# A change to a kernel

A Trainium2 kernel in raw Bass. Each change is traced through the code before it is run; then its result is given, and at the end why.

## The inputs

From the reference program:

~~~python
kernel_name = 'mk_xattn_ffn_d1_seqx_r8_81d914'
~~~

The reference program's inputs, by name, type and shape:

~~~text
x: float32 [8, 56, 128]
ctx_1024: float32 [8, 1500, 128]
mask_BxS_ik0: int32 [8, 56]
L0_xattn_Wq: float32 [128, 1024]
L0_xattn_Wkv: float32 [128, 2048]
L0_xattn_Wout: float32 [1024, 128]
L0_xattn_bout: float32 [128]
L0_ffn_w1: float32 [8, 128, 512]
L0_ffn_b1: float32 [8, 512]
L0_ffn_w2: float32 [8, 512, 128]
L0_ffn_b2: float32 [8, 128]
~~~

## The kernel

This version passes the check below. Parts that the changes do not touch are left out, as marked.

~~~python
from contextlib import ExitStack
import concourse.bass as bass
from concourse import mybir
F32 = mybir.dt.float32
F32R = mybir.dt.float32r
I32 = mybir.dt.int32
ALU = mybir.AluOpType
ACT = mybir.ActivationFunctionType
AX = mybir.AxisListType
HEADS = 16
DIM_HEAD = 64
SCALE = DIM_HEAD ** -0.5
MASK_NEG = 1000000.0
LN_EPS = 1e-5
GELU_CUBIC = 0.044715
GELU_SLOPE = 2.0 * (2.0 / 3.141592653589793) ** 0.5
P = 128
class Batch:
    def __init__(self, i, off):
        self.i, self.off, self.parity = i, off, off % 2
    def at(self, c, k):
        if self.i is None:
            return c * self.off + k
        return self.i * (2 * c) + (c * self.off + k)
    def at_every_other(self, c, k):
        if self.i is None:
            return c * (self.off // 2) + k
        return self.i * c + (c * (self.off // 2) + k)
    def later(self, n):
        return Batch(self.i, self.off + n)
    def pick(self, t):
        return t[:, self.off, :] if self.i is None else t[:, bass.ds(self.at(1, 0), 1), :].rearrange("p a q -> p (a q)")
class Tally:
    def __init__(self, per_round, rounds):
        self.per_round, self.rounds, self.n, self.i, self.start = per_round, rounds, 0, None, 0
    def enter(self, i):
        self.i, self.start = i, self.n
    def leave(self):
        assert self.n - self.start == self.per_round, (self.n - self.start, self.per_round)
        self.i, self.n = None, self.start + self.per_round * self.rounds
    def value(self, n=None):
        n = self.n if n is None else n
        return n if self.i is None else self.i * self.per_round + n
    def add(self):
        self.n += 1
        return self.value()
def wait(eng, sem, value):
    if not isinstance(value, int) or value > 0:
        eng.wait_ge(sem, value)
def xattn_ffn(nc, x_pairs, ctx, ctx_t, mask_q, wq_t, wk_t, wv_t, w_out, b_out, w1, b1_t, w2, b2, out):
    B, N, D = out.shape
    M = ctx.shape[1]
    E, _, FF = w1.shape
    TM = 12
    MT = M // TM
    Q = HEADS * N
    QT = Q // P
    CH = Q // 2
    KM = 3
    MC = M // KM
    PAIRS = B // 2
    ROUNDS = PAIRS - 1
    FT = FF // P
    HP = HEADS // 2
    TOK = 64
    RING = 6
    assert D == P and MT * TM == M and QT * P == Q and MC * KM == M and E == B and TM % RING == 0
    CTXT_LO_AT, QK_LO_AT = [2, 6, 7], [2, 3]
    REFINE_AT, ATT_N_AT, Z_AT = (3, 3), (4, 3), (6, 2)
    QK_HI_AT = (0, 0)
    CTXT_HI_AT = [(0, 1), (0, 2), (1, 0)]
    MAX_AT = [
        [(1, 1), (1, 2), (2, 0), (2, 1), (2, 2), (3, 2), (4, 0), (4, 2), (5, 0), (5, 2), (6, 0),
         (6, 1), (6, 2), (7, 0), (8, 0), (8, 2), (9, 0), (9, 1), (9, 2), (10, 1), (10, 2)],
        [(1, 1), (1, 2), (2, 0), (2, 1), (2, 2), (3, 2), (4, 0), (4, 2), (5, 0), (5, 2), (6, 0),
         (6, 2), (7, 0), (7, 1), (8, 0), (8, 1), (8, 2), (9, 1), (9, 2), (10, 1), (10, 2)],
    ]
    SUM_AT, Y_AT, ZT_AT, HID_AT, OUT_AT = (3, 0), (5, 2), (7, 2), (8, 1), (11, 2)
    SUM_DRAINED = (3, 2)
    FOLD_AT = [(3, 0), (3, 1), (3, 2), (4, 0)]
    SHIFT_AT = (0, 1)
    SEEDED = TM - 2
    assert all(len(m) == QT * KM and SHIFT_AT < m[0] for m in MAX_AT)
    FIRST_JOBS = 2 + 2 * QT * KM + 2 + 4
    ROUND_JOBS = 2 * (QT * KM + 2 + 2) + 4
    with ExitStack() as stack:
        def sb(name, shape, dt=F32):
            return stack.enter_context(nc.sbuf_tensor(name, shape, dt))
        def sem(name):
            return stack.enter_context(nc.semaphore(name))
# ... lines 91 to 94 left out
        qk = sb("qk", [P, B, Q])
        qk_hi = sb("qk_hi", [P, 2, Q], F32R)
        qk_lo = sb("qk_lo", [P, 2, Q], F32R)
        ex = sb("ex", [P, RING, Q])
        ex_sum = sb("ex_sum", [P, 2, Q])
        shift_diag = sb("shift_diag", [P, QT, P], F32R)
        shift_row = sb("shift_row", [P, Q])
        chunk_max = sb("chunk_max", [P, KM, QT])
        row_max = sb("row_max", [P, 3, QT])
        att = sb("att", [P, Q])
        log_sum = sb("log_sum", [P, Q])
        inv_sum = sb("inv_sum", [P, Q])
        att_n = sb("att_n", [P, HEADS, P])
# ... lines 108 to 140 left out
        ps_s = stack.enter_context(nc.psum_tensor("ps_s", [P, 2, 2, 512], F32))
        ps_a = stack.enter_context(nc.psum_tensor("ps_a", [P, 2, 512], F32))
        ps_x = stack.enter_context(nc.psum_tensor("ps_x", [P, 2, 512], F32))
# ... lines 144 to 149 left out
        later_filled, later_drained = sem("later_filled"), sem("later_drained")
        xn_ready, qk_filled, qk_drained = sem("xn_ready"), sem("qk_filled"), sem("qk_drained")
        ctxt_hi_ready, ctxt_lo_ready = sem("ctxt_hi_ready"), sem("ctxt_lo_ready")
        qk_hi_ready, qk_lo_ready = sem("qk_hi_ready"), sem("qk_lo_ready")
        shift_ready, seeded = sem("shift_ready"), sem("seeded")
        scores_ready, ex_ready = sem("scores_ready"), sem("ex_ready")
        ex_summed, pv_done, att_ready = sem("ex_summed"), sem("pv_done"), sem("att_ready")
        job_ready, job_free = sem("job_ready"), sem("job_free")
        inv_ready, att_n_ready = sem("inv_ready"), sem("att_n_ready")
        var_ready, rstd_ready, z_ready = sem("var_ready"), sem("rstd_ready"), sem("z_ready")
        gelu_in_ready, gelu_exp_ready, gelu_ready = sem("gelu_in_ready"), sem("gelu_exp_ready"), sem("gelu_ready")
        gelu_capped, sigmoid_ready = sem("gelu_capped"), sem("sigmoid_ready")
        vec_step, act_step = sem("vec_step"), sem("act_step")
        block = stack.enter_context(nc.Block())
        def half(t):
            return t.rearrange("p (c q) -> p c q", c=2)
        def folded_heads(w, n):
            return w[:, :, :].rearrange("p (j r) d -> p r j d", r=2)[:, n % 2, 4 * (n // 2):4 * (n // 2) + 4, :]
        def tokens_of(first, end):
            return xn_t[:, first:end, :].rearrange("p i (e n) -> p (i e) n", e=2)[:, :, 0:N]
        def later_bank(h):
            return ps_a[:, h % 2, 0:(B - 2) * N].rearrange("p (b n) -> p b n", n=N)
        def new_jobs():
            return Tally(ROUND_JOBS, ROUNDS)
        @block.sync
        def _(sp):
# ... lines 176 to 179 left out
            def load_batch(b):
                n = b.at(1, 0)
                wait(sp, ctxt_lo_ready, b.at(KM, 0))
                sp.dma_start(ctxt_raw[:, :], ctx_t[bass.ds(n, 1), :, :].rearrange("a d m -> d (a m)")).then_inc(ctxt_in, 16)
                wait(sp, pv_done, b.at(TM, -TM))
                sp.dma_start(ctx_sb[0:MT, b.parity, :, :], ctx[bass.ds(n, 1), :, :].rearrange("a (t p) d -> p (a t) d", t=TM)).then_inc(ctx_in[b.parity], 16)
            def load_experts(i):
                sp.dma_start(w1_sb[:, :, :], w1[bass.ds(i * 2, 2), :, :].rearrange("e d f -> d e f")).then_inc(ffn_in, 16)
                for e in range(2):
                    sp.dma_start(w2_sb[:, e, :, :], w2[bass.ds(i * 2 + e, 1), :, :].rearrange("a (t p) d -> p (a t) d", p=P)).then_inc(ffn_in, 16)
            def store_batch(i, e):
                sp.dma_start(out[bass.ds(i * 2 + e, 1), :, :].rearrange("a n d -> (a n) d"),
                             out_sb[TOK * e:TOK * e + N, :]).then_inc(out_stored, 16)
            def store_pair(i, drained):
                sp.wait_ge(job_free, drained)
                for e in range(2):
                    store_batch(i, e)
                sp.wait_ge(out_stored, i * 32 + 32)
# ... lines 198 to 209 left out
                load_batch(Batch(i, 4))
                store_pair(i, i * ROUND_JOBS + FIRST_JOBS + ROUND_JOBS)
                load_experts(i + 1)
            load_batch(Batch(None, B - 1))
            store_pair(ROUNDS - 1, FIRST_JOBS + ROUNDS * ROUND_JOBS)
            load_experts(ROUNDS)
            for e, drained in enumerate((2 + 2 + 4, 2 + 2 + 4 + 2 + 4)):
                sp.wait_ge(job_free, FIRST_JOBS + ROUNDS * ROUND_JOBS + drained)
                store_batch(ROUNDS, e)
            sp.wait_ge(out_stored, 32 * PAIRS)
        @block.tensor
        def _(pe):
            jobs = new_jobs()
            def job():
                wait(pe, job_free, jobs.value(jobs.n - 1))
                bank = jobs.n % 2
                jobs.add()
                return ps_x[:, bank, :]
            def fold(bank, raw, n):
                j0, r = 4 * (n // 2), n % 2
                for j in range(j0, j0 + 4):
                    mm = nc.tensor.matmul(bank[:, (j - j0) * P:(j - j0 + 1) * P],
                                          raw[64 * r:64 * r + 64, 0, j, :], raw[64 * r:64 * r + 64, 1, j, :],
                                          start=True, stop=True)
                return mm
            def fold_qk(n):
                wait(pe, fold_drained, n - 1)
                pe.wait_ge(wqk_in[n // 2], 32)
                fold(ps_a[:, n % 2, :], wqk_raw, n).then_inc(fold_filled, 1)
            def fold_vo_job(n):
                bank = job()
                if n == 0:
                    pe.wait_ge(wvo_in, 32)
                fold(bank, wvo_raw, n).then_inc(job_ready, 1)
            def queries(bank, j):
                for k in range(4):
                    mm = nc.tensor.matmul(bank[:, k * 2 * N:(k + 1) * 2 * N].rearrange("p (b n) -> p b n", n=N),
                                          w_qk[:, 4 * j + k, :], tokens_of(0, 1), start=True, stop=True)
                mm.then_inc(qk_filled, 1)
            def later_queries(h):
                wait(pe, later_drained, h - 1)
                nc.tensor.matmul(later_bank(h), w_qk[:, h, :], tokens_of(1, PAIRS), start=True, stop=True).then_inc(later_filled, 1)
            def scores(b, t, between):
                u = b.parity
                seed = t >= 2
                if seed:
                    pe.wait_ge(seeded, b.at(SEEDED, t - 1))
                else:
                    wait(pe, ex_ready, b.at(TM, t - 1))
                if t == 0:
                    if b.i is None and b.off == 0:
                        pe.wait_ge(qk_drained, HEADS // 4)
                    pe.wait_ge(ctxt_lo_ready, b.at(KM, KM))
                    pe.wait_ge(qk_lo_ready, b.at(2, 2))
                rows = slice(t * MT, (t + 1) * MT)
                chunks = [slice(c * CH, (c + 1) * CH) for c in range(2)]
                dst = [ps_s[0:MT, t % 2, c, 0:CH] for c in range(2)]
                for n, (a, q) in enumerate([(ctxt_hi, qk_hi), (ctxt_hi, qk_lo), (ctxt_lo, qk_hi)]):
                    if n == 2:
                        between()
                    for c in range(2):
                        mm = nc.tensor.matmul(dst[c], a[:, u, rows], q[:, u, chunks[c]], start=(n == 0 and not seed),
                                              stop=(n == 2 and seed), skip_group_check=seed)
                if not seed:
                    pe.wait_ge(shift_ready, b.at(1, 1))
                    for c in range(2):
                        mm = shift_rows(dst[c], MT, c, start=False)
                mm.then_inc(scores_ready, 1)
            def shift_rows(dst, rows, c, start):
                diag = shift_diag[:, :, :].rearrange("p t q -> p (t q)")
                return nc.tensor.matmul(dst, ones_r[:, 0:rows], diag[:, c * CH:(c + 1) * CH], start=start, stop=True)
            def probs_ctx(b, t, between=None):
                u = b.parity
                pe.wait_ge(ex_ready, b.at(TM, t + 1))
                if t == 0:
                    pe.wait_ge(ctx_in[b.parity], b.at_every_other(16, 16))
                    wait(pe, att_ready, b.at(1, 0))
                    if b.i is None and b.off == 0:
                        pe.wait_ge(later_drained, HEADS)
                for c in range(2):
                    if c == 1 and between is not None:
                        between()
                    mm = nc.tensor.matmul(ps_a[:, c, 0:CH], ctx_sb[0:MT, u, t, :], ex[0:MT, t % RING, c * CH:(c + 1) * CH],
                                          start=(t == 0), stop=(t == TM - 1))
                mm.then_inc(pv_done, 1)
            def max_job(b, k, t):
                bank = job()
                u = b.parity
                nc.tensor.matmul(bank[:, 0:MC], qk_hi[:, u, t * P:(t + 1) * P], ctxt_hi[:, u, k * MC:(k + 1) * MC],
                                 start=True, stop=True).then_inc(job_ready, 1)
            def sum_jobs(b):
                pe.wait_ge(ex_summed, b.at(TM - 1, TM - 1))
                for c in range(2):
                    nc.tensor.matmul(job()[:, 0:CH], ones[0:MT, :], ex_sum[0:MT, b.parity, c * CH:(c + 1) * CH],
                                     start=True, stop=True).then_inc(job_ready, 1)
            def y_job(pair):
                bank = job()
                for h in range(HEADS):
                    if h == 0:
                        pe.wait_ge(att_n_ready, 1 + (pair.at_pair(1, 2) if pair.half is None else B - 1 + pair.half))
                    if h == HP and pair.half == 1:
                        pe.wait_ge(att_n_ready, 1 + B + 1)
                    mm = nc.tensor.matmul(bank[pair.tokens(), 0:D], att_n[:, h, pair.tokens()], w_vo[:, h, :],
                                          start=(h == 0), stop=(h == HEADS - 1))
                mm.then_inc(job_ready, 1)
            zt_drained = [None]
            def zt_job(pair):
                bank = job()
                pe.wait_ge(z_ready, pair.at_pair(1))
                tokens = pair.tokens()
                nc.tensor.transpose(bank[:, tokens], z[tokens, :], ident[tokens, tokens]).then_inc(job_ready, 1)
                zt_drained[0] = jobs.value()
            def hidden_job(pair):
                bank = job()
                pe.wait_ge(job_free, zt_drained[0])
                pe.wait_ge(ffn_in, pair.at_pair(1, 48))
                for e in pair.experts():
# ... lines 327 to 331 left out
            def out_job(pair):
                bank = job()
                pe.wait_ge(gelu_ready, pair.at_pair(1))
                for e in pair.experts():
                    for f in range(FT):
                        mm = nc.tensor.matmul(bank[e * TOK:(e + 1) * TOK, 0:D], hid[:, e * FT + f, :], w2_sb[:, e, f, :],
                                              start=(f == 0), stop=(f == FT - 1))
                mm.then_inc(job_ready, 1)
            def iteration(b, prepare=True, pair=None):
                def jobs_at(at):
                    if at == SHIFT_AT:
                        for c in range(2):
                            shift_rows(job()[:, 0:CH], P, c, start=True).then_inc(job_ready, 1)
                    if b.off == 0 and at in FOLD_AT:
                        fold_vo_job(FOLD_AT.index(at))
                    if b.off > 0 and at == SUM_AT:
                        sum_jobs(b.later(-1))
                    if prepare and at in MAX_AT[b.parity]:
                        k, t = divmod(MAX_AT[b.parity].index(at), QT)
                        if t == 0:
                            pe.wait_ge(ctxt_hi_ready, b.later(1).at(KM, k + 1))
                        if (k, t) == (0, 0):
                            pe.wait_ge(qk_hi_ready, b.later(1).at(1, 0))
                        max_job(b.later(1), k, t)
                    if pair is not None:
                        for place, do in ((Y_AT, y_job), (ZT_AT, zt_job), (HID_AT, hidden_job), (OUT_AT, out_job)):
                            if at == place:
                                do(pair)
                for t in range(TM):
                    scores(b, t, lambda: jobs_at((t, 0)))
                    jobs_at((t, 1))
                    if t >= 2:
                        probs_ctx(b, t - 2, lambda: jobs_at((t, 2)))
                    elif b.off > 0:
                        probs_ctx(b.later(-1), TM - 2 + t, lambda: jobs_at((t, 2)))
                    else:
                        jobs_at((t, 2))
            def xnt_job(first, end, step):
                bank = job()
                pe.wait_ge(xn_ready, step)
                for i in range(first, end):
                    mm = nc.tensor.transpose(bank[:, (i - first) * P:(i - first + 1) * P], xn_tok[:, i, :], ident[:, :])
                mm.then_inc(job_ready, 1)
            def keep_clock(n):
                for _ in range(n):
                    nc.tensor.matmul(ps_s[:, 1, 1, 0:P], ones[:, :], ones[:, :], start=True, stop=True)
# ... lines 378 to 383 left out
            xnt_job(0, 1, 1)
            pe.wait_ge(job_free, jobs.value())
            maxima = 0
            def next_max():
                nonlocal maxima
                t, k = divmod(maxima, KM)
                pe.wait_ge(qk_drained, -(-(t + 1) * P // (4 * N)))
                pe.wait_ge(ctxt_hi_ready, k + 1)
                max_job(first, k, t)
                maxima += 1
            def first_queries(j):
                if j % 2 == 0:
                    pe.wait_ge(fold_drained, j + 2)
                queries(ps_s[:, j // 2, j % 2, :], j)
# ... lines 398 to 405 left out
            for j in (2, 3):
                first_queries(j)
                next_max()
            pe.wait_ge(job_free, xnt_jobs)
            for h in range(HEADS):
                next_max()
# ... lines 412 to 433 left out
        def _(act):
            jobs = new_jobs()
            steps = Tally(2 * 2 + 1 + 1, ROUNDS)
            def exponentials(b, t):
                slot = t % RING
                src = ps_s[0:MT, t % 2, :, 0:CH]
                act.wait_ge(scores_ready, b.at(TM, t + 1))
                wait(act, pv_done, b.at(TM, t - RING + 1))
                wait(act, ex_summed, b.at(TM - 1, max(t - RING, 1)) if t >= RING else b.at(TM - 1, t - RING + 1))
                nc.scalar.activation(half(ex[0:MT, slot, :]), src, ACT.Exp, scale=SCALE).then_inc(ex_ready, 1)
            def seed(b, t):
                act.wait_ge(ex_ready, b.at(TM, t - 1))
                if t == 2:
                    act.wait_ge(job_free, jobs.value())
                nc.scalar.copy(ps_s[0:MT, t % 2, :, 0:CH], half(shift_row[0:MT, :])).then_inc(seeded, 1)
            def att_out(b):
                act.wait_ge(pv_done, b.at(TM, TM))
                act.wait_ge(att_n_ready, b.at(1, 1))
                nc.scalar.copy(half(att[:, :]), ps_a[:, :, 0:CH]).then_inc(att_ready, 1)
            def inverse_sums(b):
                act.wait_ge(att_n_ready, b.at(1, 1))
                logs = []
                def logarithm(c):
                    n = jobs.n
                    jobs.add()
                    act.wait_ge(job_ready, jobs.value(n + 1))
                    nc.scalar.activation(log_sum[:, c * CH:(c + 1) * CH], ps_x[:, n % 2, 0:CH], ACT.Ln).then_inc(act_step, 1)
                    logs.append(steps.add())
                def inverse(c):
                    cols = slice(c * CH, (c + 1) * CH)
                    act.wait_ge(act_step, logs[c])
                    nc.scalar.activation(inv_sum[:, cols], log_sum[:, cols], ACT.Exp, scale=-1.0).then_inc(inv_ready, 1)
                logarithm(0)
                if b.off == B - 1:
                    inverse(0)
                    logarithm(1)
                else:
                    logarithm(1)
                    inverse(0)
                inverse(1)
            def inverse_std(rows, first, end, value):
                act.wait_ge(var_ready, value)
                nc.scalar.activation(logv[rows, first:end], veps[rows, first:end], ACT.Ln).then_inc(act_step, 1)
                act.wait_ge(act_step, steps.add())
                nc.scalar.activation(rstd0[rows, first:end], logv[rows, first:end], ACT.Exp, scale=-0.5).then_inc(rstd_ready, 1)
            def gelu_exp(pair):
                act.wait_ge(gelu_in_ready, pair.at_pair(1))
                g = pair.tokens(2 * FT)
                nc.scalar.activation(hid_e[:, g, :], hid_u[:, g, :], ACT.Exp, scale=-GELU_SLOPE).then_inc(gelu_exp_ready, 1)
            def gelu_sigmoid(pair):
                act.wait_ge(gelu_capped, pair.at_pair(1))
                g = pair.tokens(2 * FT)
                nc.scalar.activation(hid_e[:, g, :], hid_u[:, g, :], ACT.Ln, bias=1.0).then_inc(act_step, 1)
                act.wait_ge(act_step, steps.add())
                nc.scalar.activation(hid_u[:, g, :], hid_e[:, g, :], ACT.Exp, scale=-1.0).then_inc(sigmoid_ready, 1)
            def iteration(b, prepare=True, pair=None):
                for t in range(TM):
                    if t == 0:
                        jobs.n += 2
                    if t == SUM_AT[0] and b.off > 0:
                        jobs.n += sum(at < SUM_AT for at in MAX_AT[b.parity]) if prepare else 0
                        inverse_sums(b.later(-1))
                        jobs.n += sum(at > SUM_AT for at in MAX_AT[b.parity]) if prepare else 0
                        jobs.n += 4 if pair is not None else 0
                    if pair is not None:
                        if t == Y_AT[0] + 1:
                            inverse_std(pair.tokens(), 0, 1, pair.at_pair(3))
                        if t == HID_AT[0] + 2:
                            gelu_exp(pair)
                        if t == HID_AT[0] + 3:
                            gelu_sigmoid(pair)
                    exponentials(b, t)
                    if t == 1 and b.off > 0:
                        att_out(b.later(-1))
                    if t + 2 < TM:
                        seed(b, t + 2)
            def drain_fold(n):
                act.wait_ge(fold_filled, n + 1)
                nc.scalar.copy(folded_heads(w_qk, n), ps_a[:, n % 2, :].rearrange("p (j d) -> p j d", d=P)).then_inc(fold_drained, 1)
            def drain_queries(j):
                act.wait_ge(qk_filled, j + 1)
                src = ps_s[:, j // 2, j % 2, 0:8 * N].rearrange("p (k e n) -> p k e n", k=4, e=2)
                cols = slice(j * 4 * N, (j + 1) * 4 * N)
                nc.scalar.copy(qk_hi[:, 0, cols].rearrange("p (k n) -> p k n", n=N), src[:, :, 0, :])
                nc.scalar.copy(qk[:, 0:2, cols].rearrange("p e (k n) -> p k e n", n=N), src).then_inc(qk_drained, 1)
            def drain_later_queries(h):
                act.wait_ge(later_filled, h + 1)
                nc.scalar.copy(qk[:, 2:B, h * N:(h + 1) * N], later_bank(h)).then_inc(later_drained, 1)
            nc.scalar.preload_act_table_set("natural_log_exp_and_others")
            inverse_std(slice(0, P), 0, 1, 1)
# ... lines 524 to 530 left out
            drain_queries(2)
            drain_queries(3)
            for h in range(HEADS):
                drain_later_queries(h)
            jobs.n = 2 + QT * KM
            iteration(Batch(None, 0))
            jobs.n = FIRST_JOBS
            with act.Fori(0, ROUNDS) as i:
                jobs.enter(i)
                steps.enter(i)
                iteration(Batch(i, 1))
                iteration(Batch(i, 2), pair=Pair(i))
            jobs.leave()
# ... lines 544 to 553 left out
        def _(dve):
# ... lines 555 to 557 left out
            def step(ins):
                ins.then_inc(vec_step, 1)
                dve.wait_ge(vec_step, steps.add())
            def filled():
                n = jobs.n
                dve.wait_ge(job_ready, jobs.value(n + 1))
                jobs.add()
                return ps_x[:, n % 2, :]
            def max_part(k, t):
                nc.vector.tensor_reduce(chunk_max[:, k, t:t + 1], filled()[:, 0:MC], AX.X, ALU.max).then_inc(job_free, 1)
            def shifts(b):
                dve.wait_ge(job_free, jobs.value())
                step(nc.vector.tensor_reduce(row_max[:, 0, :], chunk_max[:, :, :].rearrange("p k t -> p t k"), AX.X, ALU.max))
                pen = negpen[:, b.off * QT:(b.off + 1) * QT] if b.i is None else negpen[:, bass.ds(b.at(QT, 0), QT)]
                step(nc.vector.scalar_tensor_tensor(out=row_max[:, 1, :], in0=row_max[:, 0, :], scalar=SCALE, in1=pen,
                                                    op0=ALU.mult, op1=ALU.add))
                step(nc.vector.scalar_tensor_tensor(out=row_max[:, 2, :], in0=row_max[:, 1, :], scalar=-1.0, in1=pen,
                                                    op0=ALU.mult, op1=ALU.add))
                nc.vector.tensor_tensor(shift_diag[:, :, :],
                                        ident8[:, :].unsqueeze(1).to_broadcast([P, QT, P]),
                                        row_max[:, 2, :].unsqueeze(2).to_broadcast([P, QT, P]), ALU.mult).then_inc(shift_ready, 1)
            def ctxt_hi_chunk(b, k):
                dve.wait_ge(ctxt_in, b.at(16, 16))
                nc.vector.tensor_copy(ctxt_hi[:, b.parity, k * MC:(k + 1) * MC], ctxt_raw[:, k * MC:(k + 1) * MC]).then_inc(ctxt_hi_ready, 1)
            def qk_hi_part(b):
                wait(dve, scores_ready, b.at(TM, -TM))
                nc.vector.tensor_copy(qk_hi[:, b.parity, :], b.pick(qk)).then_inc(qk_hi_ready, 1)
            def drain_sum(b, c):
                bank = filled()
                cols = slice(c * CH, (c + 1) * CH)
                dve.wait_ge(inv_ready, b.at(2, c + 1))
                nc.vector.tensor_tensor(log_sum[:, cols], bank[:, 0:CH], inv_sum[:, cols], ALU.mult).then_inc(job_free, 1)
                drained[0] = jobs.value()
            def refine_inverse(first=0, end=HEADS):
                cols = slice(first * N, end * N)
                dve.wait_ge(job_free, drained[0])
                step(nc.vector.scalar_tensor_tensor(out=inv_sum[:, cols], in0=log_sum[:, cols], scalar=2.0, in1=inv_sum[:, cols],
                                                    op0=ALU.subtract, op1=ALU.mult, reverse0=True))
            def normalise_att(b, first=0, end=HEADS):
                cols = slice(first * N, end * N)
                dve.wait_ge(att_ready, b.at(1, 1))
                nc.vector.tensor_tensor(att_n[:, first:end, TOK * b.parity:TOK * b.parity + N],
                                        att[:, cols].rearrange("p (h n) -> p h n", n=N),
                                        inv_sum[:, cols].rearrange("p (h n) -> p h n", n=N), ALU.mult).then_inc(att_n_ready, 1)
            def refine_rstd(rows, first, end, value):
                c = slice(first, end)
                dve.wait_ge(rstd_ready, value)
                step(nc.vector.tensor_tensor(corr[rows, c], veps[rows, c], rstd0[rows, c], ALU.mult))
                step(nc.vector.tensor_tensor(rstd[rows, c], corr[rows, c], rstd0[rows, c], ALU.mult))
                step(nc.vector.tensor_scalar(corr[rows, c], rstd[rows, c], -0.5, 1.5, ALU.mult, ALU.add))
                step(nc.vector.tensor_tensor(rstd[rows, c], corr[rows, c], rstd0[rows, c], ALU.mult))
            def residual(pair):
                r = pair.tokens()
                bank = filled()
                nc.vector.tensor_tensor(x1[r, :], bank[r, 0:D], pair.pick(x_tok)[r], ALU.add).then_inc(job_free, 1)
                dve.wait_ge(job_free, jobs.value())
                step(nc.vector.bn_stats(stats[r, 0, :], x1[r, :]))
                nc.vector.tensor_tensor(x2[r, :], x1[r, :], pair.pick(b2_sb)[r], ALU.add)
                step(nc.vector.bn_aggr(meanvar[r, 0, :], stats[r, 0, :]))
                nc.vector.tensor_scalar(veps[r, 0:1], meanvar[r, 0, 1:2], LN_EPS, None, ALU.add).then_inc(var_ready, 1)
            def normalise(pair):
                r = pair.tokens()
                refine_rstd(r, 0, 1, pair.at_pair(3))
                nc.vector.tensor_scalar(z[r, :], x1[r, :], meanvar[r, 0, 0:1], rstd[r, 0:1], ALU.subtract, ALU.mult).then_inc(z_ready, 1)
            def z_transposed(pair):
                r = pair.tokens()
                nc.vector.tensor_copy(z_t[:, r], filled()[:, r]).then_inc(job_free, 1)
            def hidden(pair):
                bank = filled().rearrange("p (g n) -> p g n", n=TOK)
                n = 2 * FT
                g = pair.tokens(n)
                b1 = b1_sb[:, pair.off * n:(pair.off + 1) * n] if pair.i is None else b1_sb[:, bass.ds(pair.i * n, n)]
                nc.vector.tensor_tensor(hid[:, g, :], bank[:, g, :], b1.unsqueeze(2).to_broadcast([P, n, TOK])[:, g, :],
                                        ALU.add).then_inc(job_free, 1)
                dve.wait_ge(job_free, jobs.value())
                step(nc.vector.scalar_tensor_tensor(out=hid_e[:, g, :], in0=hid[:, g, :], scalar=GELU_CUBIC, in1=hid[:, g, :],
                                                    op0=ALU.mult, op1=ALU.mult))
                nc.vector.scalar_tensor_tensor(out=hid_u[:, g, :], in0=hid_e[:, g, :], scalar=1.0, in1=hid[:, g, :],
                                               op0=ALU.add, op1=ALU.mult).then_inc(gelu_in_ready, 1)
            def gelu_cap(pair):
                dve.wait_ge(gelu_exp_ready, pair.at_pair(1))
                g = pair.tokens(2 * FT)
                nc.vector.tensor_scalar(hid_u[:, g, :], hid_e[:, g, :], 2.0 ** 63, None, ALU.min).then_inc(gelu_capped, 1)
            def gelu(pair):
                dve.wait_ge(sigmoid_ready, pair.at_pair(1))
                g = pair.tokens(2 * FT)
                nc.vector.tensor_tensor(hid[:, g, :], hid[:, g, :], hid_u[:, g, :], ALU.mult).then_inc(gelu_ready, 1)
            def output(pair):
                r = pair.tokens()
                nc.vector.tensor_tensor(out_sb[r, :], filled()[r, 0:D], x2[r, :], ALU.add).then_inc(job_free, 1)
            def folded(n):
                nc.vector.tensor_copy(folded_heads(w_vo, n), filled().rearrange("p (j d) -> p j d", d=P)).then_inc(job_free, 1)
            def xn_transposed(first, end):
                nc.vector.tensor_copy(xn_t[:, first:end, :].rearrange("p i n -> p (i n)"),
                                      filled()[:, 0:(end - first) * P]).then_inc(job_free, 1)
            def iteration(b, prepare=True, pair=None):
                def drain(at):
                    if at == SHIFT_AT:
                        wait(dve, seeded, b.at(SEEDED, 0))
                        for c in range(2):
                            nc.vector.tensor_copy(shift_row[:, c * CH:(c + 1) * CH], filled()[:, 0:CH]).then_inc(job_free, 1)
                    if b.off == 0 and at in FOLD_AT:
                        folded(FOLD_AT.index(at))
                    if b.off > 0 and at == SUM_DRAINED:
                        for c in range(2):
                            drain_sum(b.later(-1), c)
                    if prepare and at in MAX_AT[b.parity]:
                        max_part(*divmod(MAX_AT[b.parity].index(at), QT))
                    if pair is not None:
                        if at == Y_AT:
                            residual(pair)
                        if at == ZT_AT:
                            z_transposed(pair)
                        if at == HID_AT:
                            hidden(pair)
                        if at == OUT_AT:
                            output(pair)
                def between(at):
                    if prepare and at == QK_HI_AT:
                        qk_hi_part(b.later(1))
                    if prepare and at in CTXT_HI_AT:
                        ctxt_hi_chunk(b.later(1), CTXT_HI_AT.index(at))
                    if b.off > 0 and at == REFINE_AT:
                        refine_inverse()
                    if b.off > 0 and at == ATT_N_AT:
                        normalise_att(b.later(-1))
                    if pair is not None and at == Z_AT:
                        normalise(pair)
                    if pair is not None and at == (HID_AT[0] + 2, 1):
                        gelu_cap(pair)
                    if pair is not None and at == (HID_AT[0] + 3, 1):
                        gelu(pair)
                    if prepare and at == (TM - 1, 1):
                        shifts(b.later(1))
                for t in range(TM):
                    drain((t, 0))
                    between((t, 0))
                    between((t, 1))
                    drain((t, 1))
                    between((t, 2))
                    drain((t, 2))
                    between((t, 3))
            def statistics(first, end):
                for i in range(first, end):
                    nc.vector.bn_stats(stats[:, i, :], x_tok[:, i, :]).then_inc(vec_step, 1)
                    steps.add()
                dve.wait_ge(vec_step, steps.value())
                for i in range(first, end):
                    nc.vector.bn_aggr(meanvar[:, i, :], stats[:, i, :]).then_inc(vec_step, 1)
                    steps.add()
                dve.wait_ge(vec_step, steps.value())
                nc.vector.tensor_scalar(veps[:, first:end], meanvar[:, first:end, 1], LN_EPS, None, ALU.add).then_inc(var_ready, 1)
            def norm_x(first, end, value):
                refine_rstd(slice(0, P), first, end, value)
                for i in range(first, end):
                    ins = nc.vector.tensor_scalar(xn_tok[:, i, :], x_tok[:, i, :], meanvar[:, i, 0:1], rstd[:, i:i + 1],
                                                  ALU.subtract, ALU.mult)
                ins.then_inc(xn_ready, 1)
            step(nc.vector.memset(ones[:, :], 1.0))
            nc.vector.tensor_copy(ones_r[:, :], ones[:, :])
            dve.wait_ge(ident_ready, 1)
            nc.vector.tensor_scalar(ident8[:, :], ident[:, :], 1.0 / SCALE, None, ALU.mult)
            dve.wait_ge(x_in, 16)
            statistics(0, 1)
            statistics(1, PAIRS)
# ... lines 723 to 725 left out
            for k in range(KM):
                ctxt_hi_chunk(Batch(None, 0), k)
            dve.wait_ge(small_in, 64)
            xn_transposed(1, PAIRS)
            step(nc.vector.tensor_scalar(negpen[:, :], mask_sb[:, :], MASK_NEG, -MASK_NEG, ALU.mult, ALU.add))
# ... lines 731 to 737 left out
            iteration(Batch(None, 0))
            dve.wait_ge(att_n_ready, 1)
            with dve.Fori(0, ROUNDS) as i:
                jobs.enter(i)
                steps.enter(i)
                iteration(Batch(i, 1))
                iteration(Batch(i, 2), pair=Pair(i))
            jobs.leave()
            steps.leave()
            last = Batch(None, B - 1)
            iteration(last, prepare=False, pair=Pair(None, ROUNDS, half=0))
            for c in range(2):
                drain_sum(last, c)
                refine_inverse(c * HP, (c + 1) * HP)
                normalise_att(last, c * HP, (c + 1) * HP)
            pair = Pair(None, ROUNDS, half=1)
            residual(pair)
            normalise(pair)
# ... lines 756 to 761 left out
        def _(pool):
            def add_tile(b, t):
                pool.wait_ge(ex_ready, b.at(TM, t + 1))
                dst = ex_sum[0:MT, b.parity, :]
                left = ex[0:MT, 0, :] if t == 1 else dst
                if t > 1:
                    pool.wait_ge(ex_summed, b.at(TM - 1, t - 1))
                nc.gpsimd.tensor_tensor(dst, left, ex[0:MT, t % RING, :], ALU.add).then_inc(ex_summed, 1)
            def qk_lo_chunk(b, c):
                if b.i is None and b.off == 0:
                    pool.wait_ge(qk_drained, 2 * (c + 1))
                else:
                    pool.wait_ge(qk_hi_ready, b.at(1, 0))
                cols = slice(c * CH, (c + 1) * CH)
                nc.gpsimd.tensor_tensor(qk_lo[:, b.parity, cols], b.pick(qk)[:, cols], qk_hi[:, b.parity, cols].bitcast(F32),
                                        ALU.subtract).then_inc(qk_lo_ready, 1)
            def ctxt_lo_chunk(b, k):
                pool.wait_ge(ctxt_hi_ready, b.at(KM, k + 1))
                cols = slice(k * MC, (k + 1) * MC)
                nc.gpsimd.tensor_tensor(ctxt_lo[:, b.parity, cols], ctxt_raw[:, cols], ctxt_hi[:, b.parity, cols].bitcast(F32),
                                        ALU.subtract).then_inc(ctxt_lo_ready, 1)
            def iteration(b, prepare=True):
                for t in range(TM):
                    if t > 0:
                        add_tile(b, t)
                    if b.off == 0 and t == FOLD_AT[-1][0] + 2:
                        pool.wait_ge(job_free, FIRST_JOBS - sum(at > FOLD_AT[-1] for at in MAX_AT[0]))
                        nc.gpsimd.memset(att_n[:, :, :], 0.0).then_inc(att_n_ready, 1)
                    if prepare and t in QK_LO_AT:
                        qk_lo_chunk(b.later(1), QK_LO_AT.index(t))
                    if prepare and t in CTXT_LO_AT:
                        ctxt_lo_chunk(b.later(1), CTXT_LO_AT.index(t))
            nc.gpsimd.memset(ident[:, :], 0.0).then_inc(const_step, 1)
            pool.wait_ge(const_step, 1)
            nc.gpsimd.affine_select(out=ident[:, :], in_=ident[:, :], compare_op=ALU.not_equal, fill=1.0, base=0,
                                    pattern=[[-1, P]], channel_multiplier=1).then_inc(ident_ready, 1)
# ... lines 798 to 806 left out
class Pair:
    def __init__(self, i, off=0, half=None):
        self.i, self.off, self.half = i, off, half
    def at_pair(self, k, c=1):
        later = 1 if self.half == 1 and c == 1 else 0
        return c * (self.off + k) + later if self.i is None else self.i * c + c * (self.off + k)
    def pick(self, t):
        return t[:, self.off, :] if self.i is None else t[:, bass.ds(self.i + self.off, 1), :].rearrange("p a d -> p (a d)")
    def tokens(self, width=P):
        return slice(0, width) if self.half is None else slice(self.half * width // 2, (self.half + 1) * width // 2)
    def experts(self):
        return (0, 1) if self.half is None else (self.half,)
def kernel(x, ctx_1024, mask_BxS_ik0, L0_xattn_Wq, L0_xattn_Wkv, L0_xattn_Wout, L0_xattn_bout,
# ... lines 820 to 826 left out
    B, N, D = x.shape
# ... lines 828 to 830 left out
    mask_q = np.tile(mask, (1, HEADS)).reshape(B, -1, P).transpose(2, 0, 1).reshape(P, -1)
# ... lines 832 to 845 left out
    args = [nc.dram_tensor(k, a.shape, mybir.dt.from_np(a.dtype), kind="ExternalInput").ap() for k, a in arrays.items()]
    out = nc.dram_tensor("out_y", (B, N, D), F32, kind="ExternalOutput").ap()
# ... lines 848 to 851 left out
~~~

## The check

Each version is built for the chip and then run in the instruction-level simulator with its race detector on. The run must end, and the outputs must be finite and agree with the reference within bounds. A version can fail by a data race, a semaphore race, a deadlock, NaN or inf, wrong values, a read of memory that it has not written, or a refusal by the build. The simulator fills memory that was never written with NaN and refuses most reads of bytes that still belong to an earlier tile.

## Change 1, to the kernel above

~~~diff
--- before.py
+++ after.py
@@ -69,19 +69,16 @@
     REFINE_AT, ATT_N_AT, Z_AT = (3, 3), (4, 3), (6, 2)
     QK_HI_AT = (0, 0)
     CTXT_HI_AT = [(0, 1), (0, 2), (1, 0)]
-    MAX_AT = [
-        [(1, 1), (1, 2), (2, 0), (2, 1), (2, 2), (3, 2), (4, 0), (4, 2), (5, 0), (5, 2), (6, 0),
-         (6, 1), (6, 2), (7, 0), (8, 0), (8, 2), (9, 0), (9, 1), (9, 2), (10, 1), (10, 2)],
-        [(1, 1), (1, 2), (2, 0), (2, 1), (2, 2), (3, 2), (4, 0), (4, 2), (5, 0), (5, 2), (6, 0),
-         (6, 2), (7, 0), (7, 1), (8, 0), (8, 1), (8, 2), (9, 1), (9, 2), (10, 1), (10, 2)],
-    ]
+    MAX_AT = [(1, 1), (1, 2), (2, 0), (2, 1), (2, 2), (3, 2), (4, 0), (4, 1), (4, 2), (5, 0), (5, 1),
+              (6, 0), (6, 1), (6, 2), (7, 0), (7, 1), (8, 0), (8, 2), (9, 0), (9, 1), (9, 2)]
     SUM_AT, Y_AT, ZT_AT, HID_AT, OUT_AT = (3, 0), (5, 2), (7, 2), (8, 1), (11, 2)
     SUM_DRAINED = (3, 2)
     FOLD_AT = [(3, 0), (3, 1), (3, 2), (4, 0)]
-    SHIFT_AT = (0, 1)
-    SEEDED = TM - 2
-    assert all(len(m) == QT * KM and SHIFT_AT < m[0] for m in MAX_AT)
-    FIRST_JOBS = 2 + 2 * QT * KM + 2 + 4
+    FIRST_SHIFT_AT, SHIFTS_AT, SHIFT_AT = (0, 1), (9, 3), (10, 2)
+    POOL_SUMS = 4
+    DVE_SUMS = TM - 1 - POOL_SUMS
+    assert len(MAX_AT) == QT * KM and FIRST_SHIFT_AT < MAX_AT[0] and MAX_AT[-1] < SHIFTS_AT < SHIFT_AT < OUT_AT
+    FIRST_JOBS = 2 + QT * KM + 2 + 4 + QT * KM + 2
     ROUND_JOBS = 2 * (QT * KM + 2 + 2) + 4
     with ExitStack() as stack:
         def sb(name, shape, dt=F32):
@@ -98,7 +95,7 @@
         ex = sb("ex", [P, RING, Q])
         ex_sum = sb("ex_sum", [P, 2, Q])
         shift_diag = sb("shift_diag", [P, QT, P], F32R)
-        shift_row = sb("shift_row", [P, Q])
+        shift_row = sb("shift_row", [P, 2, Q])
         chunk_max = sb("chunk_max", [P, KM, QT])
         row_max = sb("row_max", [P, 3, QT])
         att = sb("att", [P, Q])
@@ -153,7 +150,8 @@
         qk_hi_ready, qk_lo_ready = sem("qk_hi_ready"), sem("qk_lo_ready")
         shift_ready, seeded = sem("shift_ready"), sem("seeded")
         scores_ready, ex_ready = sem("scores_ready"), sem("ex_ready")
-        ex_summed, pv_done, att_ready = sem("ex_summed"), sem("pv_done"), sem("att_ready")
+        ex_summed_first, ex_summed_last = sem("ex_summed_first"), sem("ex_summed_last")
+        pv_done, att_ready = sem("pv_done"), sem("att_ready")
         job_ready, job_free = sem("job_ready"), sem("job_free")
         inv_ready, att_n_ready = sem("inv_ready"), sem("att_n_ready")
         var_ready, rstd_ready, z_ready = sem("var_ready"), sem("rstd_ready"), sem("z_ready")
@@ -213,7 +211,7 @@
             load_batch(Batch(None, B - 1))
             store_pair(ROUNDS - 1, FIRST_JOBS + ROUNDS * ROUND_JOBS)
             load_experts(ROUNDS)
-            for e, drained in enumerate((2 + 2 + 4, 2 + 2 + 4 + 2 + 4)):
+            for e, drained in enumerate((2 + 4, 2 + 4 + 2 + 4)):
                 sp.wait_ge(job_free, FIRST_JOBS + ROUNDS * ROUND_JOBS + drained)
                 store_batch(ROUNDS, e)
             sp.wait_ge(out_stored, 32 * PAIRS)
@@ -251,9 +249,9 @@
                 nc.tensor.matmul(later_bank(h), w_qk[:, h, :], tokens_of(1, PAIRS), start=True, stop=True).then_inc(later_filled, 1)
             def scores(b, t, between):
                 u = b.parity
-                seed = t >= 2
+                seed = t >= 2 or b.i is not None or b.off > 0
                 if seed:
-                    pe.wait_ge(seeded, b.at(SEEDED, t - 1))
+                    pe.wait_ge(seeded, b.at(TM, t - 1))
                 else:
                     wait(pe, ex_ready, b.at(TM, t - 1))
                 if t == 0:
@@ -298,7 +296,7 @@
                 nc.tensor.matmul(bank[:, 0:MC], qk_hi[:, u, t * P:(t + 1) * P], ctxt_hi[:, u, k * MC:(k + 1) * MC],
                                  start=True, stop=True).then_inc(job_ready, 1)
             def sum_jobs(b):
-                pe.wait_ge(ex_summed, b.at(TM - 1, TM - 1))
+                pe.wait_ge(ex_summed_last, b.at(DVE_SUMS, DVE_SUMS))
                 for c in range(2):
                     nc.tensor.matmul(job()[:, 0:CH], ones[0:MT, :], ex_sum[0:MT, b.parity, c * CH:(c + 1) * CH],
                                      start=True, stop=True).then_inc(job_ready, 1)
@@ -339,15 +337,17 @@
                 mm.then_inc(job_ready, 1)
             def iteration(b, prepare=True, pair=None):
                 def jobs_at(at):
-                    if at == SHIFT_AT:
+                    if (b.off == 0 and at == FIRST_SHIFT_AT) or (prepare and at == SHIFT_AT):
+                        if at == SHIFT_AT:
+                            pe.wait_ge(shift_ready, b.later(1).at(1, 1))
                         for c in range(2):
                             shift_rows(job()[:, 0:CH], P, c, start=True).then_inc(job_ready, 1)
                     if b.off == 0 and at in FOLD_AT:
                         fold_vo_job(FOLD_AT.index(at))
                     if b.off > 0 and at == SUM_AT:
                         sum_jobs(b.later(-1))
-                    if prepare and at in MAX_AT[b.parity]:
-                        k, t = divmod(MAX_AT[b.parity].index(at), QT)
+                    if prepare and at in MAX_AT:
+                        k, t = divmod(MAX_AT.index(at), QT)
                         if t == 0:
                             pe.wait_ge(ctxt_hi_ready, b.later(1).at(KM, k + 1))
                         if (k, t) == (0, 0):
@@ -439,13 +439,17 @@
                 src = ps_s[0:MT, t % 2, :, 0:CH]
                 act.wait_ge(scores_ready, b.at(TM, t + 1))
                 wait(act, pv_done, b.at(TM, t - RING + 1))
-                wait(act, ex_summed, b.at(TM - 1, max(t - RING, 1)) if t >= RING else b.at(TM - 1, t - RING + 1))
+                old = t - RING
+                if 0 <= old <= POOL_SUMS:
+                    act.wait_ge(ex_summed_first, b.at(POOL_SUMS, max(old, 1)))
+                else:
+                    wait(act, ex_summed_last, b.at(DVE_SUMS, old - POOL_SUMS if old > 0 else old + 1))
                 nc.scalar.activation(half(ex[0:MT, slot, :]), src, ACT.Exp, scale=SCALE).then_inc(ex_ready, 1)
             def seed(b, t):
                 act.wait_ge(ex_ready, b.at(TM, t - 1))
-                if t == 2:
+                if t == (2 if b.i is None and b.off == 0 else 0):
                     act.wait_ge(job_free, jobs.value())
-                nc.scalar.copy(ps_s[0:MT, t % 2, :, 0:CH], half(shift_row[0:MT, :])).then_inc(seeded, 1)
+                nc.scalar.copy(ps_s[0:MT, t % 2, :, 0:CH], half(shift_row[0:MT, b.parity, :])).then_inc(seeded, 1)
             def att_out(b):
                 act.wait_ge(pv_done, b.at(TM, TM))
                 act.wait_ge(att_n_ready, b.at(1, 1))
@@ -488,13 +492,13 @@
                 nc.scalar.activation(hid_u[:, g, :], hid_e[:, g, :], ACT.Exp, scale=-1.0).then_inc(sigmoid_ready, 1)
             def iteration(b, prepare=True, pair=None):
                 for t in range(TM):
-                    if t == 0:
+                    if t == 0 and b.off == 0:
                         jobs.n += 2
                     if t == SUM_AT[0] and b.off > 0:
-                        jobs.n += sum(at < SUM_AT for at in MAX_AT[b.parity]) if prepare else 0
+                        jobs.n += sum(at < SUM_AT for at in MAX_AT) if prepare else 0
                         inverse_sums(b.later(-1))
-                        jobs.n += sum(at > SUM_AT for at in MAX_AT[b.parity]) if prepare else 0
-                        jobs.n += 4 if pair is not None else 0
+                        jobs.n += sum(at > SUM_AT for at in MAX_AT) if prepare else 0
+                        jobs.n += 3 if pair is not None else 0
                     if pair is not None:
                         if t == Y_AT[0] + 1:
                             inverse_std(pair.tokens(), 0, 1, pair.at_pair(3))
@@ -505,8 +509,14 @@
                     exponentials(b, t)
                     if t == 1 and b.off > 0:
                         att_out(b.later(-1))
+                    if t == SHIFT_AT[0] and prepare:
+                        jobs.n += 2 + (4 + len(MAX_AT) if b.off == 0 else 0)
                     if t + 2 < TM:
                         seed(b, t + 2)
+                    elif prepare:
+                        seed(b.later(1), t + 2 - TM)
+                    if t == TM - 1 and pair is not None:
+                        jobs.n += 1
             def drain_fold(n):
                 act.wait_ge(fold_filled, n + 1)
                 nc.scalar.copy(folded_heads(w_qk, n), ps_a[:, n % 2, :].rearrange("p (j d) -> p j d", d=P)).then_inc(fold_drained, 1)
@@ -534,7 +544,7 @@
                 drain_later_queries(h)
             jobs.n = 2 + QT * KM
             iteration(Batch(None, 0))
-            jobs.n = FIRST_JOBS
+            assert jobs.n == FIRST_JOBS
             with act.Fori(0, ROUNDS) as i:
                 jobs.enter(i)
                 steps.enter(i)
@@ -563,6 +573,14 @@
                 dve.wait_ge(job_ready, jobs.value(n + 1))
                 jobs.add()
                 return ps_x[:, n % 2, :]
+            def add_tile(b, t):
+                dve.wait_ge(ex_ready, b.at(TM, t + 1))
+                dst = ex_sum[0:MT, b.parity, :]
+                if t == POOL_SUMS + 1:
+                    dve.wait_ge(ex_summed_first, b.at(POOL_SUMS, POOL_SUMS))
+                else:
+                    dve.wait_ge(ex_summed_last, b.at(DVE_SUMS, t - 1 - POOL_SUMS))
+                nc.vector.tensor_tensor(dst, dst, ex[0:MT, t % RING, :], ALU.add).then_inc(ex_summed_last, 1)
             def max_part(k, t):
                 nc.vector.tensor_reduce(chunk_max[:, k, t:t + 1], filled()[:, 0:MC], AX.X, ALU.max).then_inc(job_free, 1)
             def shifts(b):
@@ -652,17 +670,18 @@
                                       filled()[:, 0:(end - first) * P]).then_inc(job_free, 1)
             def iteration(b, prepare=True, pair=None):
                 def drain(at):
-                    if at == SHIFT_AT:
-                        wait(dve, seeded, b.at(SEEDED, 0))
+                    if (b.off == 0 and at == FIRST_SHIFT_AT) or (prepare and at == SHIFT_AT):
+                        u = b.parity if at == FIRST_SHIFT_AT else 1 - b.parity
+                        wait(dve, seeded, b.at(TM, -2))
                         for c in range(2):
-                            nc.vector.tensor_copy(shift_row[:, c * CH:(c + 1) * CH], filled()[:, 0:CH]).then_inc(job_free, 1)
+                            nc.vector.tensor_copy(shift_row[:, u, c * CH:(c + 1) * CH], filled()[:, 0:CH]).then_inc(job_free, 1)
                     if b.off == 0 and at in FOLD_AT:
                         folded(FOLD_AT.index(at))
                     if b.off > 0 and at == SUM_DRAINED:
                         for c in range(2):
                             drain_sum(b.later(-1), c)
-                    if prepare and at in MAX_AT[b.parity]:
-                        max_part(*divmod(MAX_AT[b.parity].index(at), QT))
+                    if prepare and at in MAX_AT:
+                        max_part(*divmod(MAX_AT.index(at), QT))
                     if pair is not None:
                         if at == Y_AT:
                             residual(pair)
@@ -687,11 +706,15 @@
                         gelu_cap(pair)
                     if pair is not None and at == (HID_AT[0] + 3, 1):
                         gelu(pair)
-                    if prepare and at == (TM - 1, 1):
+                    if prepare and at == SHIFTS_AT:
                         shifts(b.later(1))
                 for t in range(TM):
                     drain((t, 0))
                     between((t, 0))
+                    if t - 1 > POOL_SUMS:
+                        add_tile(b, t - 1)
+                    elif t == 0 and b.off > 0:
+                        add_tile(b.later(-1), TM - 1)
                     between((t, 1))
                     drain((t, 1))
                     between((t, 2))
@@ -746,6 +769,7 @@
             steps.leave()
             last = Batch(None, B - 1)
             iteration(last, prepare=False, pair=Pair(None, ROUNDS, half=0))
+            add_tile(last, TM - 1)
             for c in range(2):
                 drain_sum(last, c)
                 refine_inverse(c * HP, (c + 1) * HP)
@@ -765,8 +789,8 @@
                 dst = ex_sum[0:MT, b.parity, :]
                 left = ex[0:MT, 0, :] if t == 1 else dst
                 if t > 1:
-                    pool.wait_ge(ex_summed, b.at(TM - 1, t - 1))
-                nc.gpsimd.tensor_tensor(dst, left, ex[0:MT, t % RING, :], ALU.add).then_inc(ex_summed, 1)
+                    pool.wait_ge(ex_summed_first, b.at(POOL_SUMS, t - 1))
+                nc.gpsimd.tensor_tensor(dst, left, ex[0:MT, t % RING, :], ALU.add).then_inc(ex_summed_first, 1)
             def qk_lo_chunk(b, c):
                 if b.i is None and b.off == 0:
                     pool.wait_ge(qk_drained, 2 * (c + 1))
@@ -782,10 +806,10 @@
                                         ALU.subtract).then_inc(ctxt_lo_ready, 1)
             def iteration(b, prepare=True):
                 for t in range(TM):
-                    if t > 0:
+                    if 1 <= t <= POOL_SUMS:
                         add_tile(b, t)
                     if b.off == 0 and t == FOLD_AT[-1][0] + 2:
-                        pool.wait_ge(job_free, FIRST_JOBS - sum(at > FOLD_AT[-1] for at in MAX_AT[0]))
+                        pool.wait_ge(job_free, FIRST_JOBS - 2 - sum(at > FOLD_AT[-1] for at in MAX_AT))
                         nc.gpsimd.memset(att_n[:, :, :], 0.0).then_inc(att_n_ready, 1)
                     if prepare and t in QK_LO_AT:
                         qk_lo_chunk(b.later(1), QK_LO_AT.index(t))
~~~

### Trace

1. Hunks in order.
- Constants: one `MAX_AT` of 21 places; `FIRST_SHIFT_AT=(0,1)`, `SHIFTS_AT=(9,3)`, `SHIFT_AT=(10,2)`; POOL_SUMS 4, DVE_SUMS 7; FIRST_JOBS rewritten.
- `shift_row` becomes [P,2,Q]. `ex_summed` splits into `ex_summed_first` and `ex_summed_last`.
- SP: the `drained` terms of the final store thresholds drop by 2.
- PE: `scores` is seeded everywhere but batch 0, t=0,1; `sum_jobs` has a new wait; shift jobs move to (10,2) of the batch before.
- ACT: ring waits, seed waits, `shift_row` parity, job counts, seeds 0 and 1 of the next batch.
- DVE: new `add_tile`, shift drain with parity, `shifts` at (9,3), one final add.
- Pool: adds 1..4 only; memset threshold.

2. Sizes. QT*KM=21 with KM=3 gives QT=7, Q=896, N=56, CH=448. MAX_AT counts 11+10=21, so the assert holds. (9,2)<(9,3)<(10,2)<(11,2) holds too. The growth is 3584 bytes per partition; the declarations at lines 91 to 94 and 108 to 140 are left out, so no total can be formed.

3. Do job numbers agree? Setup has 2+21=23. Batch 0 adds 2 first shift, 4 folds, 21 maxima and 2 shift: 52=FIRST_JOBS. A round is 2*(2+21+2)+4=54=ROUND_JOBS. PE and DVE both take shift, fold, sum, max in that order at one place, so (3,2) and (4,0) match. (5,2), (7,2) and (8,1) are not in MAX_AT. `OUT_AT` is still the last job of a pair iteration, so `store_pair` holds. The last batch has 2 sums+4, then 2+4: thresholds 6 and 12, as written.

4. ACT's own count. Batch 0: 23, +2 at t=0 =25, at t=10 +2+4+21=52; the assert holds. Off 1: 52, +5 maxima before (3,0), sums are jobs 57 and 58, then +16=75, and +2 at t=10=77. Off 2: 77+5+2+16+3=103, +2=105 before `seed(b.later(1), 0)`, +1 at t=11=106=52+54. Y, ZT and HID precede the shift and OUT follows it, so 3 then 1 is correct. The last batch: 2+3+1=6. Lines 544 to 553 are left out.

5. Seed counts. Batch 0 makes 10 seeds (t=2..11), each later batch 12. Batch n, tile t is number 10+12(n-1)+t+1 = 12n+t-1, exactly `b.at(TM, t - 1)`. Batch 1 t=0 waits 11, and 10+1=11. For off 1 in the loop it is 24i+11.

6. Can a seed overwrite scores still being read? `seed(b+1,0)` waits `ex_ready` at 12(n+1)-1, which is exp of tile 10, the previous reader of bank pair 0. `seed(b+1,1)` waits 12(n+1), tile 11, bank pair 1. PE writes them only after `seeded`, so dropping the `ex_ready` wait for t=0,1 leaves the order intact. Meanwhile PE works on tile 11 in the other pair: no collision.

7. Are the has_written bits set for start=False at t=0,1? The Trainium skill's PSUM page says ScalarE writes do not change them and that a matmul without first_mm adds where they are set. Batch 0 writes both parities and both chunks with start=True at columns 0:448; the same rows and columns follow for ever. Printed loop code has no other start=True on `ps_s`; `keep_clock` has one, and its call sites are not shown. The bits stay set on the printed lines.

8. `shift_row`. The writer for batch n+1 at (10,2) uses `1 - b.parity` and waits `seeded` 12n-2, which is all seeds through batch n-1: 10+12(n-1). Those are the last readers of that half. The reader takes `b.parity` and waits `job_free` 52, 77 or 105, after both halves of the columns are copied. Batch 0 uses half 0 with job_free 25. Closed.

9. `shift_diag`. DVE writes it at (9,3) after `job_free` covers all 21 maxima. Earlier readers are the shift jobs already drained and, for batch 0, the scores of t=0,1, older on PE than a max job DVE has waited for; that page says matmuls complete in order. PE waits `shift_ready` at `b.later(1).at(1,1)`: 2 for batch 0, 2i+3 for off 1. FIRST_SHIFT follows `scores(b,0)`, which waited for 1. `chunk_max` is read before the next batch writes it, behind a step wait. Each `shifts` still takes 3 steps, so `steps` keeps its round total.

10. Ring waits, RING=6. Batch n, t=6: old 0, first at 4n+1, the add that reads tiles 0 and 1. t=7..10: old 1..4, first at 4n+old. t=11: old 5, last at 7n+1, the DVE add of tile 5. t=0: old -6, last 7n-5; batch n-1 tile 6 is 7(n-1)+2, equal. t=5: 7n, tile 11. All name the proper consumer, and `pv_done` is unchanged.

11. `ex_sum` chain. DVE tile 5 waits first 4n+4; tile t waits last at t-5, the preceding add. The VectorE page says DRAIN does not make a same-engine read safe, and the semaphore is there. The Pool add t=1 of batch n overwrites the half that the sums of n-2 read: it waits `ex_ready` of batch n, behind `scores_ready` from PE matmuls later than those sums. Operands are F32 SBUF starting at partition 0, legal on VectorE. Off 1, t=0 uses `later(-1)`: ex_ready 24i+12, parity 0, right.

12. Does DVE now stall in a cycle? At t=6 it drains (6,0), then waits exp 5, which ACT reaches before `inverse_std` has anything further to ask. Tile 9 at t=10 needs exp 9, ahead of `gelu_exp` on ACT; `gelu_cap` follows. ACT's `seed(b+1,0)` waits the (10,2) drain; PE needs `shift_ready` from (9,3) and `seeded` tile 10 from ACT t=8; DVE needs only `gelu_exp` at ACT t=10, before that seed. At t=11, DVE adds tile 10, ACT has `gelu_capped`, DVE runs `gelu`, PE does OUT. Exp 5 of the next batch needs add 11, done at DVE t=0 after `qk_hi_part`, whose wait is the preceding batch's scores. `sum_jobs` at (3,0) also follows it. No cycle.

13. Pool lost its `ex_ready` waits above tile 4. `ctxt_lo_chunk` at t=6,7 overwrites a half last read by scores of the preceding batch; the t=2 add already waited for this batch's exp 2. The memset threshold is 52-2-14=36: 23+2+4 folds+7 maxima through (4,0)=36. Its `att_n_ready` readers still wait.

14. At the end `add_tile(last, TM - 1)` gives last 7B, what `sum_jobs(last)` asks. It follows the OUT drain, which does not need the sum.

15. Weighing. No fault was found. The riskiest new access is the early seed of the next batch's tile 0 into `ps_s` from the other half of `shift_row`, closed by `act.wait_ge(job_free, jobs.value())` with 52, 77 and 105 and by `ex_ready` at `b.at(TM, t - 1)`. The residue is SBUF space and unseen callers. The forecast is a pass.

Verdict before the run: it passes the check (chance of passing: 88 in 100).

### Result

The version passed the check. It also gave the right result on a Trainium2 chip.

## Why change 1 passed

A near version failed with a semaphore race:

~~~text
SemaphoreRace: Pool (I-2850) increments semaphore 127:ex_summed from 11 to 12 and is not ordered after DVE (I-2208)'s wait for it >= 10, which can be met by DVE (I-2179) (incremented it to 10) and also by this update: on hardware the wait may pass after either.
~~~

From that version to this one:

~~~diff
--- before.py
+++ after.py
@@ -77,4 +77,5 @@
     FIRST_SHIFT_AT, SHIFTS_AT, SHIFT_AT = (0, 1), (9, 3), (10, 2)
     POOL_SUMS = 4
+    DVE_SUMS = TM - 1 - POOL_SUMS
     assert len(MAX_AT) == QT * KM and FIRST_SHIFT_AT < MAX_AT[0] and MAX_AT[-1] < SHIFTS_AT < SHIFT_AT < OUT_AT
     FIRST_JOBS = 2 + QT * KM + 2 + 4 + QT * KM + 2
@@ -150,5 +151,6 @@
         shift_ready, seeded = sem("shift_ready"), sem("seeded")
         scores_ready, ex_ready = sem("scores_ready"), sem("ex_ready")
-        ex_summed, pv_done, att_ready = sem("ex_summed"), sem("pv_done"), sem("att_ready")
+        ex_summed_first, ex_summed_last = sem("ex_summed_first"), sem("ex_summed_last")
+        pv_done, att_ready = sem("pv_done"), sem("att_ready")
         job_ready, job_free = sem("job_ready"), sem("job_free")
         inv_ready, att_n_ready = sem("inv_ready"), sem("att_n_ready")
@@ -295,5 +297,5 @@
                                  start=True, stop=True).then_inc(job_ready, 1)
             def sum_jobs(b):
-                pe.wait_ge(ex_summed, b.at(TM - 1, TM - 1))
+                pe.wait_ge(ex_summed_last, b.at(DVE_SUMS, DVE_SUMS))
                 for c in range(2):
                     nc.tensor.matmul(job()[:, 0:CH], ones[0:MT, :], ex_sum[0:MT, b.parity, c * CH:(c + 1) * CH],
@@ -438,5 +440,9 @@
                 act.wait_ge(scores_ready, b.at(TM, t + 1))
                 wait(act, pv_done, b.at(TM, t - RING + 1))
-                wait(act, ex_summed, b.at(TM - 1, max(t - RING, 1)) if t >= RING else b.at(TM - 1, t - RING + 1))
+                old = t - RING
+                if 0 <= old <= POOL_SUMS:
+                    act.wait_ge(ex_summed_first, b.at(POOL_SUMS, max(old, 1)))
+                else:
+                    wait(act, ex_summed_last, b.at(DVE_SUMS, old - POOL_SUMS if old > 0 else old + 1))
                 nc.scalar.activation(half(ex[0:MT, slot, :]), src, ACT.Exp, scale=SCALE).then_inc(ex_ready, 1)
             def seed(b, t):
@@ -571,6 +577,9 @@
                 dve.wait_ge(ex_ready, b.at(TM, t + 1))
                 dst = ex_sum[0:MT, b.parity, :]
-                dve.wait_ge(ex_summed, b.at(TM - 1, t - 1))
-                nc.vector.tensor_tensor(dst, dst, ex[0:MT, t % RING, :], ALU.add).then_inc(ex_summed, 1)
+                if t == POOL_SUMS + 1:
+                    dve.wait_ge(ex_summed_first, b.at(POOL_SUMS, POOL_SUMS))
+                else:
+                    dve.wait_ge(ex_summed_last, b.at(DVE_SUMS, t - 1 - POOL_SUMS))
+                nc.vector.tensor_tensor(dst, dst, ex[0:MT, t % RING, :], ALU.add).then_inc(ex_summed_last, 1)
             def max_part(k, t):
                 nc.vector.tensor_reduce(chunk_max[:, k, t:t + 1], filled()[:, 0:MC], AX.X, ALU.max).then_inc(job_free, 1)
@@ -781,6 +790,6 @@
                 left = ex[0:MT, 0, :] if t == 1 else dst
                 if t > 1:
-                    pool.wait_ge(ex_summed, b.at(TM - 1, t - 1))
-                nc.gpsimd.tensor_tensor(dst, left, ex[0:MT, t % RING, :], ALU.add).then_inc(ex_summed, 1)
+                    pool.wait_ge(ex_summed_first, b.at(POOL_SUMS, t - 1))
+                nc.gpsimd.tensor_tensor(dst, left, ex[0:MT, t % RING, :], ALU.add).then_inc(ex_summed_first, 1)
             def qk_lo_chunk(b, c):
                 if b.i is None and b.off == 0:
~~~

The weak place is the running sum in `ex_sum`, now built by two engines: Pool adds tiles 1 to 4, DVE tiles 5 to 11. The near version counted both on one `ex_summed`. Batch 0's add of tile 11 waits for 10, which the DVE add of tile 10 supplies. Pool's first add of batch 1 waits only for `ex_ready` 14. The exponential behind that waits for 7 sums in that version (`b.at(TM - 1, t - RING + 1)`, 11-6+1 = 6 for tile 0, 7 for tile 1), so nothing orders Pool after DVE's wait or after the add of tile 10 that the wait counts. That matches the message: Pool's 11 to 12 against a wait for 10. Had Pool come early, its increment could make 10 before tile 10's add finished (not run).

Here `ex_summed_first` is incremented by Pool only and `ex_summed_last` by DVE only. Pool's first increment of batch 1 makes 5. It follows exponential 1 of that batch, which waits for `ex_summed_last` at 7-5+1 = 3, the add of tile 7; DVE's wait `b.at(POOL_SUMS, POOL_SUMS)` for 4 is earlier on its queue. The deciding rule, that a wait must not be open to another engine's increment ordered neither after it nor after the increments it counts, fits the message. In the kernel before the change all sums were Pool's.

The trace in hindsight. The forecast was right. Steps 10 and 11 come nearest: they match each threshold to its add (7n-5, 7n, 4n+old; tile 5 on first 4n+4, tile t on last at t-5), and these recount correctly. Neither asks which engines increment a semaphore or whether a next-batch increment could meet an older wait, so the reason for the split is missed; step 15 ranks the early seed instead. Steps 2, 4, 7 and 15 leave space, lines after the rounds and callers of `keep_clock` to unseen lines. The result settles the space and, for the runs made, those doubts.

To carry over. When a chain of adds is divided between two engines, list who increments each semaphore and check that the next batch's first increment is ordered after every older wait it could meet, or after the increments which that wait counts; one semaphore per incrementing engine made that hold here.
